# A change to a kernel

A Trainium2 kernel in Tile for eight cores. Each change is traced through the code before it is run; then its result is given, and at the end why.

## The inputs

From the reference program:

~~~python
kernel_name = 'mk_recurrent_d2_jaxref_r4_5bc175'
~~~

The reference program's inputs, by name, type and shape, before any split over the cores:

~~~text
L0_attn_x: bfloat16 [4, 1024, 256]
L0_attn_Wz: bfloat16 [256, 256]
L0_attn_bz: bfloat16 [256]
L0_attn_Wh: bfloat16 [256, 256]
L0_attn_bh: bfloat16 [256]
L0_ffn_gate_weight: bfloat16 [16, 256]
L0_ffn_e_bias: bfloat16 [16]
L0_ffn_gate_proj: bfloat16 [16, 128, 256]
L0_ffn_up_proj: bfloat16 [16, 128, 256]
L0_ffn_down_proj: bfloat16 [16, 256, 128]
L1_attn_theta: bfloat16 [16, 16]
L1_attn_W_c: bfloat16 [256, 256]
L1_attn_b_c: bfloat16 [256]
L1_ffn_router_w: bfloat16 [16, 256]
L1_ffn_correction_bias: bfloat16 [16]
L1_ffn_gate_w: bfloat16 [16, 256, 64]
L1_ffn_up_w: bfloat16 [16, 256, 64]
L1_ffn_down_w: bfloat16 [16, 64, 256]
L1_ffn_shared_gate_w: bfloat16 [512, 256]
L1_ffn_shared_up_w: bfloat16 [512, 256]
L1_ffn_shared_down_w: bfloat16 [256, 512]
~~~

## The kernel

This version passes the check below.

~~~python
from contextlib import ExitStack
import numpy as np
import concourse.bass as bass
from concourse import mybir
from concourse.libnrt import (
    PhysicalAddress,
    get_dma_mask_from_physical,
    logical_to_physical_core_id,
)
from concourse.masks import make_identity
BF = mybir.dt.bfloat16
F32 = mybir.dt.float32
I32 = mybir.dt.int32
ACT = mybir.ActivationFunctionType
OP = mybir.AluOpType
AX = mybir.AxisListType
ENG = mybir.EngineType
MESH = ("core_a", "core_b")
GROUPS = [list(range(8))]
BIG = 3.0e38
TWO_PI = 6.283185307179586
TINY = 1.0e-30
UP_ON_ACT = ((1, 0, 3), (1, 1, 1), (1, 1, 5), (1, 1, 0), (1, 1, 2), (1, 1, 3))
def input_shard_spec():
    return {"L0_attn_x": (MESH, "hbm", None)}
def route(arm, rank):
    node = arm.node_id_4
    lg = arm.logical - arm.logical % 8 + rank
    src = logical_to_physical_core_id(arm.logical % 128, node & 1, trn_type="TRN2")
    dst = logical_to_physical_core_id(lg % 128, node & 1, trn_type="TRN2")
    pa = PhysicalAddress.from_phys(dst, node_id=node)
    return pa, get_dma_mask_from_physical(src, dst)
def kernel(tc, ins, outs):
    nc = tc.nc
    out = outs[0]
    x_d = ins["L0_attn_x"]
    pid = nc.partition_id()
    V, A, G, P, S = nc.vector, nc.scalar, nc.gpsimd, nc.tensor, nc.sync
    masks = np.zeros((8, 17, 2), np.float32)
    for r in range(8):
        for k in range(2):
            masks[r, 2 * (r - 1) + k if r % 2 else 16, k] = 1.0
    mask_d = nc.inline_tensor(masks.reshape(8, 34), name="carry_mask")
    cT_d = nc.dram_tensor("combT_scratch", [3, 16, 256], BF, kind="Internal")
    def flat(name, pat):
        return ins[name][:].rearrange(pat)
    with (
        tc.tile_pool(name="w", bufs=1) as wp,
        tc.tile_pool(name="act", bufs=1) as ap,
        tc.tile_pool(name="rot", bufs=3) as rp,
        tc.tile_pool(name="small", bufs=2) as sp,
        tc.tile_pool(name="ps", bufs=2, space=bass.MemoryType.PSUM) as pp,
        ExitStack() as order,
    ):
        order.enter_context(tc.manual_schedule())
        xt = ap.tile([128, 4, 256], BF, name="xt")
        for hf in range(2):
            (S if hf == 0 else A).dma_start(
                out=xt[:, 2 * hf : 2 * hf + 2, :],
                in_=x_d[0, 256 * hf : 256 * hf + 256, :].rearrange("(t p) c -> p t c", p=128),
            )
        ident = wp.tile([128, 128], BF, name="ident")
        make_identity(nc, ident[:])
        nhalf = wp.tile([128, 2], F32, name="nhalf")
        G.memset(nhalf[:], -0.5)
        junk = wp.tile([128, 512], BF, name="junk")
        V.memset(junk[:], 0.0)
        tiny = wp.tile([128, 1], F32, name="tiny")
        V.memset(tiny[:], TINY)
        warm = wp.tile([128, 1], F32, name="warm")
        A.activation(warm[:], tiny[:], ACT.Sigmoid)
        hall = ap.tile([17, 128], F32, name="hall")
        V.memset(hall[:], 2.0)
        gs = wp.tile([128, 4, 8], F32, name="gs")
        V.memset(gs[:], -BIG)
        top2 = wp.tile([128, 4, 4, 8], F32, name="top2")
        V.memset(top2[:], 2.0e38)
        top4 = wp.tile([128, 4, 2, 8], F32, name="top4")
        V.memset(top4[:], 2.0e38)
        def vec2(name):
            t = wp.tile([128, 2], BF, name=name + "_b")
            with nc.allow_non_contiguous_dma(reason="bias columns"):
                G.dma_start(out=t[:], in_=ins[name][:].rearrange("(k p) -> p k", p=128))
            return t
        def row(name, n):
            t = wp.tile([128, n], BF, name=name + "_r")
            G.dma_start(out=t[:], in_=ins[name][:].unsqueeze(0).to_broadcast([128, n]))
            return t
        gwT = wp.tile([128, 2, 16], BF, name="gwT")
        wzT = wp.tile([128, 2, 256], BF, name="wzT")
        whT = wp.tile([128, 2, 256], BF, name="whT")
        gpT = wp.tile([128, 2, 2048], BF, name="gpT")
        upT = wp.tile([128, 2, 2048], BF, name="upT")
        dnT = wp.tile([128, 1, 4096], BF, name="dnT")
        gp_f = flat("L0_ffn_gate_proj", "e i h -> (e i) h")
        up_f = flat("L0_ffn_up_proj", "e i h -> (e i) h")
        dn_f = flat("L0_ffn_down_proj", "e h i -> (e h) i")
        T_ = S.dma_start_transpose
        def l0_weights(lo, hi, what):
            s, s2 = slice(lo, hi), slice(2 * lo, 2 * hi)
            if "g" in what:
                T_(out=gpT[:, :, s], in_=gp_f[s, :])
                T_(out=upT[:, :, s], in_=up_f[s, :])
            if "d" in what:
                T_(out=dnT[:, :, s2], in_=dn_f[s2, :])
        l0_weights(0, 512, "g")
        T_(out=gwT[:], in_=ins["L0_ffn_gate_weight"][:])
        T_(out=wzT[:], in_=ins["L0_attn_Wz"][:])
        T_(out=whT[:], in_=ins["L0_attn_Wh"][:])
        l0_weights(512, 1024, "g")
        l0_weights(1024, 2048, "g")
        rwT = wp.tile([128, 2, 16], BF, name="rwT")
        sgT = wp.tile([128, 2, 512], BF, name="sgT")
        suT = wp.tile([128, 2, 512], BF, name="suT")
        sdT = wp.tile([128, 4, 256], BF, name="sdT")
        wcT = wp.tile([128, 2, 256], BF, name="wcT")
        gw1 = wp.tile([128, 2, 16, 64], BF, name="gw1")
        uw1 = wp.tile([128, 2, 16, 64], BF, name="uw1")
        dw1 = wp.tile([128, 8, 256], BF, name="dw1")
        eb_r = row("L0_ffn_e_bias", 16)
        bz_b = vec2("L0_attn_bz")
        bh_b = vec2("L0_attn_bh")
        sel16 = wp.tile([16, 16, 128], BF, name="sel16")
        V.tensor_copy(sel16[:], ident[0:16, 0:16].unsqueeze(2).to_broadcast([16, 16, 128]))
        sel64 = wp.tile([16, 16, 64], BF, name="sel64")
        def ln_stats(src, tag, mid=None):
            st = sp.tile([128, 2, 6], F32, name="st" + tag, tag="st")
            mv = sp.tile([128, 2, 2], F32, name="mv" + tag, tag="mv")
            for t in range(2):
                V.bn_stats(out=st[:, t, :], in_=src[:, t, :])
            if mid:
                mid()
            for t in range(2):
                V.bn_aggr(out=mv[:, t, :], in_=st[:, t, :])
            rs = sp.tile([128, 2], F32, name="rs" + tag, tag="rs")
            ve = sp.tile([128, 2], F32, name="ve" + tag, tag="ve")
            V.tensor_scalar(out=ve[:], in0=mv[:, :, 1], scalar1=1e-5, scalar2=None, op0=OP.add)
            G.tensor_tensor(out=rs[:], in0=ve[:], in1=nhalf[:], op=OP.pow)
            return mv, rs
        def ln_apply(src, mv, rs, tag, dve_tiles):
            nm = sp.tile([128, 2], F32, name="nmr" + tag, tag="nmr")
            V.scalar_tensor_tensor(out=nm[:], in0=mv[:, :, 0], scalar=-1.0, in1=rs[:], op0=OP.mult, op1=OP.mult)
            xn = sp.tile([128, 2, 256], BF, name="xn" + tag, tag="xn")
            for t in range(2):
                if t in dve_tiles:
                    V.tensor_scalar(
                        out=xn[:, t, :], in0=src[:, t, :], scalar1=mv[:, t, 0:1], scalar2=rs[:, t : t + 1],
                        op0=OP.subtract, op1=OP.mult,
                    )
                else:
                    A.activation(xn[:, t, :], src[:, t, :], ACT.Identity, bias=nm[:, t : t + 1], scale=rs[:, t : t + 1])
            return xn
        def ln_transpose(xn, dst, hf, tag, eng):
            pt = pp.tile([128, 2, 2, 128], BF, name="pt" + tag, tag="m")
            for t in range(2):
                for k in range(2):
                    P.transpose(out=pt[:, k, t, :], in_=xn[:, t, 128 * k : 128 * k + 128], identity=ident[:])
            (V.tensor_copy if eng == "v" else A.copy)(
                dst[:, :, 256 * hf : 256 * hf + 256], pt[:].rearrange("p k t c -> p k (t c)")
            )
        def router_logits(xnT, wT, t0, nt, layer):
            tg = "L%d%d" % (layer, t0)
            lg = pp.tile([128, nt, 16], F32, name="lg" + tg, tag="m")
            for t in range(nt):
                for k in range(2):
                    c0 = 128 * (t0 + t)
                    P.matmul(lg[:, t, :], lhsT=xnT[:, k, c0 : c0 + 128], rhs=wT[:, k, :], start=k == 0, stop=k == 1)
            sl = sp.tile([128, nt, 16], F32, name="sl" + tg, tag="sl")
            if layer == 0:
                A.activation(sl[:], lg[:], ACT.Sigmoid)
            else:
                A.activation(sl[:], lg[:], ACT.Silu, bias=tiny[:])
            return lg, sl
        def router_pick(lg, sl, bias, t0, nt, layer, mid=None):
            tg = "L%d%d" % (layer, t0)
            def T(shape, nm):
                return sp.tile(shape, F32, name=nm + tg, tag=nm)
            if layer == 0:
                sc = sl
            else:
                sc = T([128, nt, 16], "sc")
                V.tensor_scalar(out=sc[:], in0=lg[:], scalar1=TINY, scalar2=None, op0=OP.add)
                V.reciprocal(out=sc[:], in_=sc[:])
                V.tensor_tensor(out=sc[:], in0=sc[:], in1=sl[:], op=OP.mult)
            sb = T([128, nt, 16], "sb")
            V.tensor_tensor(out=sb[:], in0=sc[:], in1=bias, op=OP.add)
            v = sb[:].rearrange("p t (g a b) -> p (t g) a b", g=4, a=2, b=2)
            hi = T([128, 4 * nt, 2], "hi")
            lo = T([128, 4 * nt, 2], "lo")
            V.tensor_tensor(out=hi[:], in0=v[:, :, :, 0], in1=v[:, :, :, 1], op=OP.max)
            V.tensor_tensor(out=lo[:], in0=v[:, :, :, 0], in1=v[:, :, :, 1], op=OP.min)
            c3 = T([128, 4 * nt, 3], "c3")
            V.tensor_tensor(out=c3[:, :, 0], in0=hi[:, :, 0], in1=hi[:, :, 1], op=OP.add)
            V.tensor_tensor(out=c3[:, :, 1:3], in0=hi[:], in1=lo[:], op=OP.add)
            V.tensor_reduce(
                out=gs[:, 0:nt, 0:4], in_=c3[:].rearrange("p (t g) c -> p t g c", t=nt), axis=AX.X, op=OP.max
            )
            rep = T([128, nt, 8], "rep")
            tmp = T([128, nt, 16], "tmp")
            for t in range(nt):
                V.max(out=top2[:, t, 0, :], in_=gs[:, t, :])
            for t in range(nt):
                V.match_replace(
                    out=rep[:, t, :], in_to_replace=top2[:, t, :, 0:2], in_values=gs[:, t, :], imm_value=BIG
                )
            if mid:
                mid()
            tv = tmp[:].rearrange("p t (g a) -> p t g a", g=4)
            sv = sb[:].rearrange("p t (g a) -> p t g a", g=4)
            if layer == 0:
                gm = T([128, nt, 4], "gm")
                V.tensor_scalar(out=gm[:], in0=rep[:, :, 0:4], scalar1=1.0e38, scalar2=None, op0=OP.is_ge)
                V.tensor_tensor(out=tv, in0=sv, in1=gm[:].unsqueeze(3).to_broadcast([128, nt, 4, 4]), op=OP.mult)
            else:
                off = T([128, nt, 4], "off")
                V.tensor_scalar(
                    out=off[:], in0=rep[:, :, 0:4], scalar1=1.0e38, scalar2=-1.0e37, op0=OP.is_lt, op1=OP.mult
                )
                V.tensor_tensor(out=tv, in0=sv, in1=off[:].unsqueeze(3).to_broadcast([128, nt, 4, 4]), op=OP.add)
            rep4 = T([128, nt, 16], "rep4")
            for t in range(nt):
                V.max(out=top4[:, t, 0, :], in_=tmp[:, t, :])
            for t in range(nt):
                V.match_replace(
                    out=rep4[:, t, :], in_to_replace=top4[:, t, :, 0:4], in_values=tmp[:, t, :], imm_value=BIG
                )
            cmb = sp.tile([128, nt, 16], BF, name="cmb" + tg, tag="cmb")
            if layer == 0:
                V.scalar_tensor_tensor(out=cmb[:], in0=rep4[:], scalar=1.0e38, in1=sc[:], op0=OP.is_ge, op1=OP.mult)
                return cmb, rep4, sc
            return lambda: router_weights(rep4, sc, cmb, nt, T)
        def router_weights(rep4, sc, cmb, nt, T):
            sel = T([128, nt, 16], "sel")
            V.scalar_tensor_tensor(out=sel[:], in0=rep4[:], scalar=1.0e38, in1=sc[:], op0=OP.is_ge, op1=OP.mult)
            den = T([128, nt], "den")
            V.tensor_reduce(out=den[:], in_=sel[:], axis=AX.X, op=OP.add)
            V.tensor_scalar(out=den[:], in0=den[:], scalar1=1e-20, scalar2=None, op0=OP.add)
            V.reciprocal(out=den[:], in_=den[:])
            V.tensor_tensor(out=cmb[:], in0=sel[:], in1=den[:].unsqueeze(2).to_broadcast([128, nt, 16]), op=OP.mult)
            return cmb
        def send_half(cb, i, row=2):
            e = slice(8 * i, 8 * i + 8)
            S.dma_start(out=cb[:, e, :], in_=cT_d[row, e, :].unsqueeze(0).to_broadcast([128, 8, 256]))
        def router_send(cmb, t0, nt, layer, tag):
            tg = "L%d%d" % (layer, t0)
            n = nt * 128
            ctp = pp.tile([16, nt, 128], BF, name="ctp" + tg, tag=tag)
            for t in range(nt):
                P.transpose(out=ctp[:, t, :], in_=cmb[:, t, :], identity=ident[:])
            ct = sp.tile([16, n], BF, name="ct" + tg, tag="ct")
            A.copy(ct[:], ctp[:].rearrange("e t c -> e (t c)"))
            if layer == 0:
                cb = rp.tile([128, 16, 256], BF, name="cb01", tag="cb0", bufs=2)
                A.dma_start(
                    out=cT_d[1:3].rearrange("h e c -> e h c"), in_=ct[:].rearrange("e (h c) -> e h c", h=2)
                )
                l0_weights(0, 1024, "d")
                send_half(cbA, 0, 1)
                l0_weights(1024, 2048, "d")
                T_(out=rwT[:], in_=ins["L1_ffn_router_w"][:])
                T_(out=sgT[:], in_=ins["L1_ffn_shared_gate_w"][:])
                T_(out=suT[:], in_=ins["L1_ffn_shared_up_w"][:])
                T_(out=sdT[:], in_=ins["L1_ffn_shared_down_w"][:])
                T_(out=wcT[:], in_=ins["L1_attn_W_c"][:])
                send_half(cb, 0)
                return ct, cb
            if t0:
                return ct
            S.dma_start(out=cT_d[t0 // 2], in_=ct[:])
            cb = rp.tile([128, 8, 256], BF, name="cb1" + tg, tag="cb1", bufs=2)
            pr = cT_d[t0 // 2].rearrange("(j two) c -> two j c", two=2)
            for i in range(2):
                S.dma_start(out=cb[64 * i : 64 * i + 64], in_=pr[i].unsqueeze(0).to_broadcast([64, 8, 256]))
            return cb
        cbA = rp.tile([128, 16, 256], BF, name="cb00", tag="cb0", bufs=2)
        def cb_spread(j):
            pb = pp.tile([128, 2, 256], F32, name="pb", tag="m")
            for e in range(2):
                P.matmul(pb[:, e, :], lhsT=sel16[:, 2 * j + e, :], rhs=ct0[:, 0:256], start=True, stop=True)
            A.copy(cbA[:, 2 * j : 2 * j + 2, :], pb[:])
        def spread_combine(j):
            pb = pp.tile([128, 2, 256], F32, name="pb1", tag="m")
            for e in range(2):
                q = 2 * j + e
                P.matmul(
                    pb[:, e, :], lhsT=sel64[:, 2 * q : 2 * q + 2, :].rearrange("p a b -> p (a b)"), rhs=ct1[:],
                    start=True, stop=True,
                )
            hw = hws[1, 1, j]
            V.tensor_tensor(out=hw[:], in0=hw[:], in1=pb[:], op=OP.mult)
        xnT = ap.tile([128, 2, 512], BF, name="xnT")
        x1 = ap.tile([128, 4, 256], F32, name="x1")
        xn1T = ap.tile([128, 2, 512], BF, name="xn1T")
        cb1 = [None, None]
        ys = {}
        hws = {}
        gus = {}
        sgs = {}
        def gate_up(L, hf, j):
            gate_mm(L, hf, j)
            gate_act(L, hf, j)
            gate_mul(L, hf, j)
        def gate_mm(L, hf, j, parts=(0, 1)):
            hs = slice(256 * hf, 256 * hf + 256)
            if 0 in parts:
                gus[L, hf, j] = pp.tile([128, 2, 2, 256], F32, name="gu%d" % L, tag="gu")
            gu = gus[L, hf, j]
            for d in parts:
                ws = ((gpT, gw1, sgT), (upT, uw1, suT))[d]
                for e in range(2):
                    for k in range(2):
                        if L == 0:
                            c0 = 128 * (2 * j + e)
                            lhsT = ws[0][:, k, c0 : c0 + 128]
                        elif j < 4:
                            e0 = 4 * j + 2 * e
                            lhsT = ws[1][:, k, e0 : e0 + 2, :].rearrange("p e h -> p (e h)")
                        else:
                            c0 = 256 * (j - 4) + 128 * e
                            lhsT = ws[2][:, k, c0 : c0 + 128]
                        P.matmul(
                            gu[:, d, e, :], lhsT=lhsT, rhs=(xnT if L == 0 else xn1T)[:, k, hs], start=k == 0, stop=k == 1
                        )
        def gate_act(L, hf, j):
            gu = gus[L, hf, j]
            sg = rp.tile([128, 2, 256], BF, name="sg", tag="sg")
            A.activation(sg[:], gu[:, 0], ACT.Silu)
            up = gu[:, 1]
            if (L, hf, j) in UP_ON_ACT:
                up = rp.tile([128, 2, 256], BF, name="up", tag="up")
                A.copy(up[:], gu[:, 1])
            sgs[L, hf, j] = sg, up
        def gate_mul(L, hf, j):
            sg, up = sgs.pop((L, hf, j))
            hw = rp.tile([128, 2, 256], BF, name="hw", tag="hw", bufs=12)
            V.tensor_tensor(out=hw[:], in0=sg[:], in1=up if (L, hf, j) not in UP_ON_ACT else up[:], op=OP.mult)
            hws[L, hf, j] = hw
        def combine(L, hf, j, eng):
            hw = hws[L, hf, j]
            cb = (cb0 if L == 0 else cb1)[hf]
            eng.tensor_tensor(out=hw[:], in0=hw[:], in1=cb[:, 2 * j : 2 * j + 2, :], op=OP.mult)
        def down(L, hf, j, first=False, last=False):
            if first:
                ys[L, hf] = pp.tile([128, 2, 256], F32, name="y%d_%d" % (L, hf), tag="y")
            y, hw = ys[L, hf], hws[L, hf, j]
            for e in range(2):
                if L == 0:
                    rhs = dnT[:, 0, 256 * (2 * j + e) : 256 * (2 * j + e) + 256]
                else:
                    rhs = dw1[:, 2 * j + e, :] if j < 4 else sdT[:, 2 * (j - 4) + e, :]
                for t in range(2):
                    P.matmul(
                        y[:, t, :], lhsT=hw[:, e, 128 * t : 128 * t + 128], rhs=rhs,
                        start=first and e == 0 and t == 0, stop=last and e == 1 and t == 1, skip_group_check=True,
                    )
        def cdown(L, hf, j, first=False, last=False, eng=None):
            combine(L, hf, j, eng or G)
            down(L, hf, j, first, last)
        xh = [xt[:, 0:2, :], xt[:, 2:4, :]]
        wu = pp.tile([128, 2, 512], F32, name="wu", tag="gu")
        def keep_warm(dst, n):
            for _ in range(n):
                P.matmul(dst, lhsT=ident[:], rhs=junk[:], start=True, stop=True)
        keep_warm(wu[:, 0, :], 11)
        stA = ln_stats(xh[0], "a0")
        xns = []
        stB = ln_stats(xh[1], "a1", mid=lambda: xns.append(ln_apply(xh[0], *stA, "a0", (0,))))
        ln_transpose(xns[0], xnT, 0, "a0", "v")
        gate_mm(0, 0, 0)
        ln_transpose(ln_apply(xh[1], *stB, "a1", (0,)), xnT, 1, "a1", "v")
        th_b = wp.tile([128, 2], BF, name="th_b")
        with nc.allow_non_contiguous_dma(reason="theta columns"):
            G.dma_start(
                out=th_b[:],
                in_=ins["L1_attn_theta"][:].rearrange("h d -> (h d)").rearrange("(k p) -> p k", p=128),
            )
        mw = wp.tile([17, 2], F32, name="mw")
        with nc.allow_non_contiguous_dma(reason="mask column"):
            G.dma_start(out=mw[:], in_=mask_d[bass.ds(pid, 1), :].rearrange("o (n k) -> (o n) k", k=2))
        cb_r = row("L1_ffn_correction_bias", 16)
        bc_r = row("L1_attn_b_c", 256)
        ebf = wp.tile([128, 4, 16], F32, name="ebf")
        hbz = wp.tile([128, 2], F32, name="hbz")
        hbh = wp.tile([128, 2], F32, name="hbh")
        bh2 = wp.tile([128, 2], F32, name="bh2")
        t1 = ap.tile([128, 2, 512], F32, name="t1")
        wh2 = wp.tile([128, 2, 256], BF, name="wh2")
        G.tensor_copy(ebf[:], eb_r[:].unsqueeze(1).to_broadcast([128, 4, 16]))
        G.tensor_scalar(out=hbz[:], in0=bz_b[:], scalar1=0.5, scalar2=None, op0=OP.mult)
        G.tensor_scalar(out=hbh[:], in0=bh_b[:], scalar1=0.5, scalar2=None, op0=OP.mult)
        G.tensor_scalar(out=bh2[:], in0=bh_b[:], scalar1=2.0, scalar2=1.0, op0=OP.mult, op1=OP.add)
        V.tensor_scalar(out=wh2[:], in0=whT[:], scalar1=2.0, scalar2=None, op0=OP.mult)
        lg0, sl0 = router_logits(xnT, gwT, 0, 4, 0)
        tt = ap.tile([128, 2, 512], F32, name="tt")
        ts = ap.tile([128, 2, 512], F32, name="ts")
        aa = ap.tile([128, 2, 512], F32, name="aa")
        bb = ap.tile([128, 2, 512], F32, name="bb")
        hh = ap.tile([128, 2, 512], F32, name="hh")
        identf = wp.tile([128, 128], F32, name="identf")
        G.tensor_copy(identf[:], ident[:])
        G.tensor_copy(sel64[:], ident[0:16, 0:16].unsqueeze(2).to_broadcast([16, 16, 64]))
        cbf = wp.tile([128, 2, 16], F32, name="cbf")
        G.tensor_copy(cbf[:], cb_r[:].unsqueeze(1).to_broadcast([128, 2, 16]))
        A.activation(warm[:], tiny[:], ACT.Silu)
        gate_mm(0, 0, 1)
        gate_act(0, 0, 0)
        gate_act(0, 0, 1)
        pres = []
        for hk in range(2):
            cs = slice(128 * hk, 128 * hk + 128)
            kz = pp.tile([128, 512], F32, name="kz%d" % hk, tag="y")
            for k in range(2):
                P.matmul(kz[:], lhsT=wzT[:, k, cs], rhs=xnT[:, k, :], start=k == 0, stop=k == 1)
            pre = pp.tile([128, 512], F32, name="pre%d" % hk, tag="m")
            for k in range(2):
                P.matmul(pre[:], lhsT=wh2[:, k, cs], rhs=xnT[:, k, :], start=k == 0, stop=k == 1)
            A.activation(tt[:, hk, :], kz[:], ACT.Tanh, bias=hbz[:, hk : hk + 1], scale=0.5)
            A.activation(ts[:, hk, :], pre[:], ACT.Tanh, bias=hbh[:, hk : hk + 1], scale=0.25)
            pres.append(pre)
        def gru_up(t, hk):
            G.tensor_scalar(out=t[:, hk, :], in0=(ts if t is ts else tt)[:, hk, :], scalar1=1.0, scalar2=1.0, op0=OP.mult, op1=OP.add)
        def gru_decay(hk):
            G.tensor_scalar(out=aa[:, hk, :], in0=tt[:, hk, :], scalar1=-0.5, scalar2=0.5, op0=OP.mult, op1=OP.add)
        gru_up(t1, 0)
        gru_up(ts, 0)
        gru_decay(0)
        gru_up(ts, 1)
        cmb0, sel0, sc0 = router_pick(lg0, sl0, ebf[:], 0, 4, 0, lambda: gate_mul(0, 0, 0))
        def gru_bits(hk):
            if hk:
                gru_decay(1)
                gru_up(t1, 1)
            V.scalar_tensor_tensor(
                out=ts[:, hk, :], in0=pres[hk][:], scalar=bh2[:, hk : hk + 1], in1=ts[:, hk, :], op0=OP.add, op1=OP.max
            )
            G.tensor_tensor(out=bb[:, hk, :], in0=ts[:, hk, :], in1=t1[:, hk, :], op=OP.mult)
        def gru_scan(hk, dst, init):
            V.tensor_tensor_scan(out=dst[:, hk, :], data0=aa[:, hk, :], data1=bb[:, hk, :], initial=init, op0=OP.mult, op1=OP.add)
        def l1_weights():
            for t, n in ((gw1, "L1_ffn_gate_w"), (uw1, "L1_ffn_up_w")):
                for k in range(2):
                    S.dma_start(out=t[:, k], in_=ins[n][:, 128 * k : 128 * k + 128, :].rearrange("e p h -> p e h"))
            S.dma_start(out=dw1[:], in_=flat("L1_ffn_down_w", "e h c -> (e h) c").rearrange("(j p) c -> p j c", p=128))
        def half_angle(src, shape, nm):
            ni = rp.tile(shape, I32, name="ni" + nm, tag="ni%d" % len(shape), bufs=2)
            V.tensor_scalar(out=ni[:], in0=src, scalar1=1.0 / TWO_PI, scalar2=None, op0=OP.mult)
            rr = rp.tile(shape, F32, name="rr" + nm, tag="rr%d" % len(shape), bufs=2)
            V.scalar_tensor_tensor(out=rr[:], in0=ni[:], scalar=-TWO_PI, in1=src, op0=OP.mult, op1=OP.add)
            return rr
        def sin_sq(rr):
            A.activation(rr[:], rr[:], ACT.Sin, scale=0.5)
            A.activation(rr[:], rr[:], ACT.Square)
        ctn = ap.tile([128, 2], F32, name="ctn")
        ctp_ = ap.tile([128, 2], F32, name="ctp_")
        pT = ap.tile([128, 2, 512], BF, name="pT")
        def cos_theta():
            rr = half_angle(th_b[:], [128, 2], "th")
            sin_sq(rr)
            V.tensor_scalar(out=ctp_[:], in0=rr[:], scalar1=-1.0, scalar2=0.5, op0=OP.mult, op1=OP.add)
            V.tensor_scalar(out=ctn[:], in0=ctp_[:], scalar1=-2.0, scalar2=None, op0=OP.mult)
        def project(rr, hf):
            sin_sq(rr)
            for k in range(2):
                G.tensor_scalar(
                    out=pT[:, k, 256 * hf : 256 * hf + 256], in0=rr[:, k, :], scalar1=ctn[:, k : k + 1],
                    scalar2=ctp_[:, k : k + 1], op0=OP.mult, op1=OP.add,
                )
        hb = ap.tile([128, 2, 512], BF, name="hb")
        hts = [None, None]
        def h_tokens(hf):
            hT = pp.tile([128, 2, 256], BF, name="hT%d" % hf, tag="m")
            for t in range(2):
                for hk in range(2):
                    c0 = 256 * hf + 128 * t
                    P.transpose(out=hT[:, t, 128 * hk : 128 * hk + 128], in_=hb[:, hk, c0 : c0 + 128], identity=ident[:])
            hts[hf] = rp.tile([128, 2, 256], BF, name="hts", tag="hts", bufs=2)
            A.mul(hts[hf][:], hT[:], 0.25)
        def residual0(hf):
            g0 = rp.tile([128, 2, 256], BF, name="gate0", tag="gate0", bufs=2)
            for t in range(2):
                A.activation(g0[:, t, :], ys[0, hf][:, t, :], ACT.Silu, scale=rden[:, 2 * hf + t : 2 * hf + t + 1])
            x1h = x1[:, 2 * hf : 2 * hf + 2, :]
            V.tensor_tensor(out=g0[:], in0=g0[:], in1=hts[hf][:], op=OP.mult)
            V.tensor_tensor(out=x1h, in0=g0[:], in1=xh[hf], op=OP.add)
            return x1h
        hend = ap.tile([128, 2], F32, name="hend")
        hrow = ap.tile([2, 128], F32, name="hrow")
        init = ap.tile([128, 2], F32, name="init")
        pO = ap.tile([128, 2, 512], BF, name="pO")
        vO = ap.tile([128, 4, 256], BF, name="vO")
        xg = ap.tile([128, 7, 4, 256], BF, name="xg")
        rden = ap.tile([128, 4], F32, name="rden")
        gate_mm(0, 0, 2)
        gate_act(0, 0, 2)
        ct0, cbB = router_send(cmb0, 0, 4, 0, "y")
        cb0 = [cbA, cbB]
        gate_mul(0, 0, 1)
        gru_bits(0)
        gru_bits(1)
        gate_mul(0, 0, 2)
        gru_scan(0, hh, 2.0)
        gate_mm(0, 0, 3)
        gate_act(0, 0, 3)
        gate_mul(0, 0, 3)
        gate_up(0, 0, 4)
        gru_scan(1, hh, 2.0)
        V.tensor_copy(hend[:], hh[:, :, 511])
        gate_up(0, 0, 5)
        combine(0, 0, 0, G)
        gate_mm(0, 0, 6)
        cb_spread(4)
        hrow_p = pp.tile([2, 128], F32, name="hrow_p", tag="m")
        P.matmul(hrow_p[:], lhsT=hend[:], rhs=identf[:], start=True, stop=True)
        A.copy(hrow[:], hrow_p[:])
        gate_act(0, 0, 6)
        gate_mul(0, 0, 6)
        down(0, 0, 0, first=True)
        cb_spread(5)
        V.scalar_tensor_tensor(out=sel0[:], in0=sel0[:], scalar=1.0e38, in1=sc0[:], op0=OP.is_ge, op1=OP.mult)
        V.tensor_reduce(out=rden[:], in_=sel0[:], axis=AX.X, op=OP.add)
        combine(0, 0, 1, G)
        for j in range(2, 6):
            combine(0, 0, j, G)
        cos_theta()
        bc_h = wp.tile([128, 2, 256], BF, name="bc_h")
        V.tensor_copy(bc_h[:, 0, :], bc_r[:])
        V.tensor_scalar(out=bc_h[:, 1, :], in0=bc_r[:], scalar1=0.5, scalar2=None, op0=OP.mult)
        with tc.collective(replica_groups=GROUPS, shared_outs=[hall[0:16, :]], sems=1) as cc:
            (recv,) = cc.sems
            inc = cc.remote_dma_broadcast_einops(hall[0:16, :], hrow[:], remote_sem=recv, repeat="R p f -> S (R p) f")
            cc.wait_inc(recv, inc, acquire=[hall[0:16, :]])
        order.close()
        order.enter_context(tc.manual_schedule(engines={ENG.PE, ENG.SP, ENG.Activation}))
        cb_spread(6)
        cb_spread(7)
        down(0, 0, 1)
        V.tensor_scalar(out=rden[:], in0=rden[:], scalar1=1e-20, scalar2=None, op0=OP.add)
        down(0, 0, 2)
        gate_up(0, 0, 7)
        V.reciprocal(out=rden[:], in_=rden[:])
        down(0, 0, 3)
        down(0, 0, 4)
        gate_up(0, 1, 0)
        down(0, 0, 5)
        gate_up(0, 1, 1)
        cdown(0, 0, 6, eng=V)
        init_p = pp.tile([128, 2], F32, name="init_p", tag="m")
        P.matmul(init_p[:], lhsT=hall[:], rhs=mw[:], start=True, stop=True)
        V.tensor_copy(init[:], init_p[:])
        V.tensor_copy(cbB[:, 8, 0:1], init[:, 0:1])
        send_half(cbB, 1)
        l1_weights()
        V.tensor_copy(pO[:, 0, 0:1], init[:, 0:1])
        V.tensor_copy(vO[:, 0, 0:1], init[:, 0:1])
        gru_scan(0, hb, init[:, 0:1])
        gru_scan(1, hb, init[:, 1:2])
        cdown(0, 0, 7, last=True)
        gate_up(0, 1, 2)
        gate_up(0, 1, 3)
        cdown(0, 1, 0, first=True)
        h_tokens(0)
        x1A = residual0(0)
        st = ln_stats(x1A, "b0")
        gate_up(0, 1, 4)
        cdown(0, 1, 1)
        gate_up(0, 1, 5)
        xn = ln_apply(x1A, *st, "b0", (0, 1))
        cdown(0, 1, 2, eng=V)
        h_tokens(1)
        gate_up(0, 1, 6)
        cdown(0, 1, 3)
        cdown(0, 1, 4)
        gate_up(0, 1, 7)
        ln_transpose(xn, xn1T, 0, "b0", "v")
        cdown(0, 1, 5, eng=V)
        lgA, slA = router_logits(xn1T, rwT, 0, 2, 1)
        cdown(0, 1, 6)
        order.close()
        order.enter_context(tc.manual_schedule(engines={ENG.PE, ENG.SP}))
        g1 = ap.tile([128, 4, 256], F32, name="g1")
        bx = ap.tile([128, 4, 256], F32, name="bx")
        def gate1_bias(hf):
            s = slice(2 * hf, 2 * hf + 2)
            G.tensor_tensor(
                out=bx[:, s, :], in0=g1[:, s, :], in1=bc_h[:, hf, :].unsqueeze(1).to_broadcast([128, 2, 256]), op=OP.mult
            )
            G.tensor_tensor(out=bx[:, s, :], in0=bx[:, s, :], in1=x1[:, s, :], op=OP.add)
        def gate1_act():
            A.activation(g1[:, 2:4, :], ys[1, 1][:], ACT.Tanh, scale=0.5)
        def gate1_rest():
            s = slice(2, 4)
            V.scalar_tensor_tensor(
                out=g1[:, s, :], in0=g1[:, s, :], scalar=1.0, in1=ys[1, 1][:], op0=OP.add, op1=OP.mult
            )
            gate1_bias(1)
        vv = ap.tile([128, 4, 256], BF, name="vv")
        def values(kp):
            vp = pp.tile([128, 2, 256], F32, name="vp", tag="m")
            for t in range(2):
                c0 = 256 * kp + 128 * t
                for k in range(2):
                    P.matmul(vp[:, t, :], lhsT=pT[:, k, c0 : c0 + 128], rhs=wcT[:, k, :], start=k == 0, stop=k == 1)
            A.copy(vv[:, 2 * kp : 2 * kp + 2, :], vp[:])
        gate_up(1, 0, 4)
        cdown(0, 1, 7, last=True)
        x1B = residual0(1)
        st = ln_stats(x1B, "b1")
        xn = ln_apply(x1B, *st, "b1", (0, 1))
        gate_up(1, 0, 5)
        gate_up(1, 0, 0)
        down(1, 0, 4, first=True)
        gate_up(1, 0, 1)
        down(1, 0, 5)
        rrA = half_angle(xn1T[:, :, 0:256], [128, 2, 256], "xA")
        weightsA = router_pick(lgA, slA, cbf[:], 0, 2, 1)
        gate_up(1, 0, 2)
        project(rrA, 0)
        order.close()
        order.enter_context(tc.manual_schedule(engines={ENG.PE, ENG.SP, ENG.DVE}))
        gate_mm(1, 0, 3, (0,))
        ln_transpose(xn, xn1T, 1, "b1", "a")
        cmbA = weightsA()
        gate_mm(1, 0, 3, (1,))
        gate_act(1, 0, 3)
        gate_mul(1, 0, 3)
        gate_up(1, 1, 4)
        rrB = half_angle(xn1T[:, :, 256:512], [128, 2, 256], "xB")
        values(0)
        lgB, slB = router_logits(xn1T, rwT, 2, 2, 1)
        cb1[0] = router_send(cmbA, 0, 2, 1, "y")
        order.close()
        order.enter_context(tc.manual_schedule(engines={ENG.PE, ENG.SP}))
        project(rrB, 1)
        gate_up(1, 1, 5)
        cmbB = router_pick(lgB, slB, cbf[:], 2, 2, 1)()
        gate_up(1, 1, 0)
        down(1, 1, 4, first=True)
        gate_up(1, 1, 1)
        down(1, 1, 5)
        gate_up(1, 1, 2)
        order.close()
        order.enter_context(tc.manual_schedule(engines={ENG.PE, ENG.SP, ENG.DVE}))
        for j in range(4):
            combine(1, 0, j, V)
        gate_up(1, 1, 3)
        values(1)
        ct1 = router_send(cmbB, 2, 2, 1, "m")
        down(1, 0, 0)
        down(1, 0, 1)
        order.close()
        order.enter_context(tc.manual_schedule(engines={ENG.PE, ENG.SP, ENG.Activation}))
        with tc.collective(replica_groups=GROUPS, shared_outs=[pO[:], vO[:]], sems=2, alternate_barrier_sems=True) as cc:
            for arm in tc.SwitchCoreId([ENG.Pool], n=256):
                pa, mask = route(arm, (arm.logical % 8) ^ 1)
                cc.remote_dma(
                    pO[:], pT[:], remote_sem=cc.sems[0], pid=pa.pnc, routing_id=pa.rid, dma_engine_mask=mask
                )
                cc.remote_dma(
                    vO[:], vv[:], remote_sem=cc.sems[1], pid=pa.pnc, routing_id=pa.rid, dma_engine_mask=mask
                )
                cc.wait_inc(cc.sems[0], bin(mask).count("1"), acquire=[pO[:]])
                cc.wait_inc(cc.sems[1], bin(mask).count("1"), acquire=[vO[:]])
        down(1, 0, 2)
        spread_combine(0)
        spread_combine(1)
        down(1, 0, 3, last=True)
        A.activation(g1[:, 0:2, :], ys[1, 0][:], ACT.Silu)
        gate1_bias(0)
        A.activation(warm[:], tiny[:], ACT.Exp)
        xo = ap.tile([128, 4, 256], BF, name="xo")
        def scores(qt):
            qs = slice(128 * qt, 128 * qt + 128)
            ss = pp.tile([128, 2, 512], F32, name="ss", tag="gu")
            for i, src in enumerate((pT, pO)):
                for k in range(2):
                    P.matmul(ss[:, i, :], lhsT=pT[:, k, qs], rhs=src[:, k, :], start=k == 0, stop=k == 1)
            nm = sp.tile([128, 1], F32, name="nm", tag="nm")
            V.tensor_reduce(out=nm[:], in_=ss[:].rearrange("p a c -> p (a c)"), axis=AX.X, op=OP.max, negate=True)
            pe = rp.tile([128, 8, 128], BF, name="pe", tag="pe", bufs=2)
            sm = sp.tile([128, 1], F32, name="sm", tag="sm", bufs=4)
            A.activation(
                pe[:].rearrange("p a c -> p (a c)"), ss[:].rearrange("p a c -> p (a c)"), ACT.Exp,
                bias=nm[:], accum_out=sm[:],
            )
            return pe, sm
        def flip(qt, pe, sm, whole=False):
            pt = pp.tile([128, 8, 128], BF, name="ptp", tag="m")
            for kt in range(8):
                P.transpose(out=pt[:, kt, :], in_=pe[:, kt, :], identity=ident[:])
            pts = rp.tile([128, 8, 128], BF, name="pts", tag="pts", bufs=3)
            if whole:
                V.tensor_copy(pts[:], pt[:])
            else:
                V.tensor_copy(pts[:, 0:4, :], pt[:, 0:4, :])
                A.copy(pts[:, 4:8, :], pt[:, 4:8, :])
            ri = sp.tile([128, 1], F32, name="ri", tag="ri", bufs=4)
            if qt < 2:
                V.tensor_scalar(out=sm[:], in0=sm[:], scalar1=0.5, scalar2=None, op0=OP.mult)
            V.reciprocal(out=ri[:], in_=sm[:])
            return pts, ri
        def weigh(qt, pts, ri):
            o = pp.tile([128, 256], F32, name="o", tag="y")
            for kt in range(8):
                P.matmul(o[:], lhsT=pts[:, kt, :], rhs=(vv if kt < 4 else vO)[:, kt % 4, :], start=kt == 0, stop=kt == 7)
            return o
        def tile_scale(qt, o, fl):
            on = rp.tile([128, 256], F32, name="on", tag="on", bufs=2)
            V.scalar_tensor_tensor(out=on[:], in0=o[:], scalar=fl[1][:], in1=g1[:, qt, :], op0=OP.mult, op1=OP.mult)
            return on
        def tile_add(qt, on):
            V.tensor_tensor(out=xo[:, qt, :], in0=on[:], in1=bx[:, qt, :], op=OP.add)
        V.tensor_copy(xg[:, 0, 0, 0:1], pO[:, 0, 0:1])
        order.close()
        order.enter_context(tc.manual_schedule(engines={ENG.PE, ENG.SP, ENG.Activation, ENG.DVE}))
        with tc.collective(replica_groups=GROUPS, shared_outs=[xg[:]], sems=4, alternate_barrier_sems=True) as cc:
            spread_combine(2)
            spread_combine(3)
            s0 = scores(0)
            s1 = scores(1)
            for j in range(4):
                down(1, 1, j, last=j == 3)
            gate1_act()
            f0 = flip(0, *s0)
            gate1_rest()
            s2 = scores(2)
            f1 = flip(1, *s1)
            s3 = scores(3)
            w0 = weigh(0, *f0)
            tile_add(0, tile_scale(0, w0, f0))
            f2 = flip(2, *s2, whole=True)
            w1 = weigh(1, *f1)
            on1 = tile_scale(1, w1, f1)
            f3 = flip(3, *s3)
            tile_add(1, on1)
            for qt, f in ((2, f2), (3, f3)):
                tile_add(qt, tile_scale(qt, weigh(qt, *f), f))
            of = out[:].rearrange("b s c -> (b s) c").rearrange("(r q p) c -> p r q c", r=8, q=4, p=128)
            for qt in range(4):
                (S if qt < 2 else A).dma_start(out=of[:, 0, qt], in_=xo[:, qt, :])
            for arm in tc.SwitchCoreId([ENG.Pool, ENG.SP], n=256):
                rank = arm.logical % 8
                if rank == 0:
                    cc.wait_entry_barrier(synchronizes=[xg[:]])
                    total = 0
                    base = arm.logical
                    for r in range(1, 8):
                        node = arm.node_id_4
                        src = logical_to_physical_core_id((base + r) % 128, node & 1, trn_type="TRN2")
                        dst = logical_to_physical_core_id(base % 128, node & 1, trn_type="TRN2")
                        total += bin(get_dma_mask_from_physical(src, dst)).count("1")
                    for qt in range(4):
                        cc.wait_inc(cc.sems[qt], total, acquire=[xg[:, :, qt, :]])
                        S.dma_start(out=of[:, 1:8, qt], in_=xg[:, :, qt, :])
                else:
                    pa, mask = route(arm, 0)
                    for qt in range(4):
                        cc.remote_dma(
                            xg[:, rank - 1, qt, :], xo[:, qt, :], remote_sem=cc.sems[qt],
                            pid=pa.pnc, routing_id=pa.rid, dma_engine_mask=mask,
                        )
~~~

## The check

Each version is built for the chip and then run in the instruction-level simulator with its race detector on. The run must end, and the outputs must be finite and agree with the reference within bounds. A version can fail by a data race, a semaphore race, a deadlock, NaN or inf, wrong values, a read of memory that it has not written, or a refusal by the build. The simulator fills memory that was never written with NaN and refuses most reads of bytes that still belong to an earlier tile. Tile gives a tile its slot at its first write; tiles of one tag take their slots in the order in which the code first writes them, while other ready work may be reordered; a deadlock over slots is found when the kernel is built.

## Change 1, to the kernel above

~~~diff
--- before.py
+++ after.py
@@ -251,7 +251,7 @@
             A.copy(ct[:], ctp[:].rearrange("e t c -> e (t c)"))
             if layer == 0:
                 cb = rp.tile([128, 16, 256], BF, name="cb01", tag="cb0", bufs=2)
-                A.dma_start(
+                S.dma_start(
                     out=cT_d[1:3].rearrange("h e c -> e h c"), in_=ct[:].rearrange("e (h c) -> e h c", h=2)
                 )
                 l0_weights(0, 1024, "d")
@@ -491,8 +491,8 @@
         xg = ap.tile([128, 7, 4, 256], BF, name="xg")
         rden = ap.tile([128, 4], F32, name="rden")
         gate_mm(0, 0, 2)
+        ct0, cbB = router_send(cmb0, 0, 4, 0, "y")
         gate_act(0, 0, 2)
-        ct0, cbB = router_send(cmb0, 0, 4, 0, "y")
         cb0 = [cbA, cbB]
         gate_mul(0, 0, 1)
         gru_bits(0)
@@ -501,21 +501,23 @@
         gru_scan(0, hh, 2.0)
         gate_mm(0, 0, 3)
         gate_act(0, 0, 3)
+        cb_spread(0)
+        cb_spread(1)
         gate_mul(0, 0, 3)
         gate_up(0, 0, 4)
+        cb_spread(2)
+        cb_spread(3)
         gru_scan(1, hh, 2.0)
         V.tensor_copy(hend[:], hh[:, :, 511])
         gate_up(0, 0, 5)
         combine(0, 0, 0, G)
         gate_mm(0, 0, 6)
-        cb_spread(4)
         hrow_p = pp.tile([2, 128], F32, name="hrow_p", tag="m")
         P.matmul(hrow_p[:], lhsT=hend[:], rhs=identf[:], start=True, stop=True)
         A.copy(hrow[:], hrow_p[:])
         gate_act(0, 0, 6)
         gate_mul(0, 0, 6)
         down(0, 0, 0, first=True)
-        cb_spread(5)
         V.scalar_tensor_tensor(out=sel0[:], in0=sel0[:], scalar=1.0e38, in1=sc0[:], op0=OP.is_ge, op1=OP.mult)
         V.tensor_reduce(out=rden[:], in_=sel0[:], axis=AX.X, op=OP.add)
         combine(0, 0, 1, G)
@@ -531,8 +533,6 @@
             cc.wait_inc(recv, inc, acquire=[hall[0:16, :]])
         order.close()
         order.enter_context(tc.manual_schedule(engines={ENG.PE, ENG.SP, ENG.Activation}))
-        cb_spread(6)
-        cb_spread(7)
         down(0, 0, 1)
         V.tensor_scalar(out=rden[:], in0=rden[:], scalar1=1e-20, scalar2=None, op0=OP.add)
         down(0, 0, 2)
~~~

### Trace

1. The diff, hunk by hunk.
- In `router_send`, layer 0, the store of `ct` into `cT_d[1:3]` moves from the `A` queue to the `S` queue.
- `router_send(cmb0, 0, 4, 0, "y")` now comes before `gate_act(0, 0, 2)`. This touches PSUM tags `y` and `gu`, and the Activation order.
- `cb_spread(0)` to `cb_spread(3)` are added around gate/up 3 and 4. They touch PSUM tag `m` and `cbA[:, 0:8, :]`.
- `cb_spread(4)` and `cb_spread(5)` go from the first schedule.
- `cb_spread(6)` and `cb_spread(7)` go from the head of the second schedule.

2. Does the moved store still precede its readers? The store writes rows 1 and 2 of `cT_d`, shape [16, 2, 256], from `ct` [16, 512]. The later readers are `send_half(cbA, 0, 1)` (row 1, experts 0 to 7) and `send_half(cb, 0)` (row 2). Both sit on the same `S` queue. The Trainium skill's DMA page says that one queue does not order a DMA's read after an earlier DMA's write, so a semaphore is needed. `cT_d` is a tracked tensor and Tile generates the waits for its write-then-read. Only the issuing queue changed, so the access pair is the same as before. The dtype is BF on both sides, so no cast is asked of the `S` queue.

3. Can the early `router_send` stall Activation? `ctp` uses tag `y` after `kz0` and `kz1`, with two slots. It therefore takes the slot of `kz0`, which is freed by the Tanh already issued for hk=0. `A.copy(ct[:], ...)` waits on PE transposes, which wait on `cmb0` from DVE. `gate_act(0, 0, 2)` then follows on Activation. DVE reaches `gate_mul(0, 0, 2)` only after `gate_mul(0, 0, 1)` and both `gru_bits`, and none of those feed the transposes. No cycle forms.

4. Tag `m` for the added spreads: two slots, last held by `pre0` and `pre1`. Their last readers are the `V.scalar_tensor_tensor` in `gru_bits(0)` and `gru_bits(1)`, written before `cb_spread(0)`. `cb_spread(0)` and `(1)` take those slots; `(2)` and `(3)` reuse them after the `A.copy` of each. `hrow_p` follows in turn. Each pb is [128, 2, 256] F32, which is 2048 bytes, one bank. The slots drain in order.

5. What do the added copies write? `A.copy(cbA[:, 2 * j : 2 * j + 2, :], pb[:])` gives:
- j=0: experts 0 and 1
- j=1: experts 2 and 3
- j=2: experts 4 and 5
- j=3: experts 6 and 7

`send_half(cbA, 0, 1)` has `e = slice(8 * i, 8 * i + 8)` with i=0, so it also writes experts 0 to 7. The values are equal: both come from columns 0:256 of `ct0`, one by a one-hot matmul, the other through DRAM. The overlap is two writes to the same bytes, which Tile orders. The Activation copy may wait for the DMA, and that DMA waits only on the `ct` copy issued earlier, so this is no hang.

6. Who now writes experts 8 to 15 of `cbA`? Before the change, `cb_spread(4)` to `(7)` wrote `cbA[:, 8:16, :]`. All four calls are removed. The remaining writers of `cbA` are the half-0 `send_half` and spreads 0 to 3. `send_half(cb, 0)` and `send_half(cbB, 1)` write the other tile of tag `cb0`, named `cb01`. No line in the new code writes `cbA[:, 8:16, :]`.

7. Are those bytes read? `combine(0, 0, j, G)` runs with `cb = cb0[0] = cbA` and reads `cb[:, 2 * j : 2 * j + 2, :]`:
- j=0: experts 0 and 1, written
- j=3: experts 6 and 7, written
- j=4 (in `for j in range(2, 6)`): experts 8 and 9, unwritten
- j=5: experts 10 and 11, unwritten
- j=6 (`cdown(0, 0, 6, eng=V)`): experts 12 and 13, unwritten
- j=7 (`cdown(0, 0, 7, last=True)`): experts 14 and 15, unwritten

Tag `cb0` has two slots and exactly two tiles, so no earlier tile of that tag filled these bytes. They hold the simulator's NaN.

8. Remaining place: `gate_act(0, 0, 6)` and `hrow_p` keep their operands, so the collective's source `hrow` is still written before it is sent.

9. Ranking: the read at `combine(0, 0, 4, G)` of 2 x 256 unwritten columns on all 128 partitions is certain on every schedule and comes before any output. The forecast is a read of memory never written.

Verdict before the run: it reads memory that it has not written, or goes out of bounds (chance of passing: 2 in 100).

### Result

The version read memory that it had not written, or went out of bounds.

~~~text
concourse.bass_interp.WorkerFailure: Worker process crashed during simulation: 1 (exit code 1), 2 (exit code 1), 3 (exit code 1), 4 (exit code 1), 5 (exit code 1), 6 (exit code 1), 7 (exit code 1), 8 (exit code 1)
Worker 1 raised RuntimeError: Attempt to read data for sbuf tensor cb00_174 (id: 35) accessed memory that's uninitialized
(The other workers' errors are in this exception's `raised`, and on stderr.)
~~~

## Trying a fix

Steps 6 and 7 found this fault. The message's `cb00_174` is `cbA`, named `cb00`; its experts 8 to 15 have no writer. Step 5's overlap shows the faulty line: `send_half(cbA, 0, 1)` repeats what spreads 0 to 3 write, so it must fetch half 1.

~~~diff
--- before.py
+++ after.py
@@ -256,5 +256,5 @@
                 )
                 l0_weights(0, 1024, "d")
-                send_half(cbA, 0, 1)
+                send_half(cbA, 1, 1)
                 l0_weights(1024, 2048, "d")
                 T_(out=rwT[:], in_=ins["L1_ffn_router_w"][:])
~~~

`cbA` now gets experts 0 to 7 from four spreads and 8 to 15 from row 1 of `cT_d`, with no overlap. The space used is unchanged. `combine(0, 0, 4, G)` gains a wait on the load, which follows the store of `ct` and the weight transposes. Tags `m`, `y` and `gu` drain in written order, so a slot deadlock looks unlikely; a fault that the crash hid, in the collectives, is the remaining risk. Chance of passing: 90 in 100.

The patched version passed the check.

The run confirms that filling experts 8 to 15 of `cbA` removes the refused read and that no later fault was hidden; the patched version was not run on a chip. The patch cures the fault: the load takes the half that no spread writes, and every hunk of the change stays. Bringing back `cb_spread(4)` to `cb_spread(7)` would also fill that half but take back part of the change. No hunk was tested alone.

## Why change 1 failed

The rule that every byte that `combine` reads here needs a writer comes from the check and the message; that the writer is missing comes from the code. In the starting kernel, which passes, `send_half(cbA, 0, 1)` filled experts 0 to 7 and spreads 4 to 7 filled the rest.

A chip would be harmed as well (not run): the combine weights of eight experts would be leftover SBUF contents, and wrong sums would follow.

The trace in hindsight. Steps 6 and 7 decided it, and both hold. Step 5 had already counted the double write of experts 0 to 7, which is the other side of the same slip. One list is short: step 2 names two later readers of rows 1 and 2 of `cT_d` and leaves out `send_half(cbB, 1)`, which reads row 2 on the same `S` queue; its conclusion is unchanged, since Tile tracks that read too. Step 5 says that the load waits only on the `ct` copy; it also waits for the store into `cT_d` and stands behind weight transposes on the `S` queue. None of these waits for a spread, so its conclusion of no hang stands. The failing run did not settle step 2, on the moved store, but the patched version keeps that line and passes in the simulator.

To carry over. When two producers split one tile and a change moves which slices one of them fills, list the slices each still writes and compare the union with every slice the consumer loop reads.
